# A change to a kernel

A Trainium2 kernel in raw Bass. Each change is traced through the code before it is run; then its result is given, and at the end why.

## The inputs

From the reference program:

~~~python
kernel_name = 'mk_flamingo_gated_d1_seqx_r4_fad4f6'
~~~

The reference program's inputs, by name, type and shape:

~~~text
x: float32 [8, 512, 256]
ctx_1024: float32 [8, 512, 256]
g_xattn: float32 [1]
g_ffn: float32 [1]
L0_ffn_wq: float32 [256, 256]
L0_ffn_wk: float32 [256, 256]
L0_ffn_wv: float32 [256, 256]
L0_ffn_wo: float32 [256, 256]
L0_ffn_w_router: float32 [256, 8]
L0_ffn_wg: float32 [8, 256, 704]
L0_ffn_wu: float32 [8, 256, 704]
L0_ffn_wd: float32 [8, 704, 256]
L0_ffn_g1: float32 [256]
L0_ffn_g2: float32 [256]
~~~

## The kernel

This version passes the check below. Parts that the changes do not touch are left out, as marked.

~~~python
from contextlib import ExitStack
import numpy as np
import concourse.bass as bass
from concourse import mybir
ALU = mybir.AluOpType
ACT = mybir.ActivationFunctionType
AX = mybir.AxisListType
F32, BF16, F32R = mybir.dt.float32, mybir.dt.bfloat16, mybir.dt.float32r
I32, U32 = mybir.dt.int32, mybir.dt.uint32
P = 128
B, S, D = 8, 512, 256
H, DH = 16, 16
E, F = 8, 704
QT = S // P
DC = D // P
HG = 4
MAX_RING = 3
G = H // HG
KROWS = 6 * DH
STACK_LOADS = 6
NEGROWS = 3
DX = D + 2
T = B * S
NT = T // P
CAP = T + P
# ... lines 26 to 32 stand in the diff
OWNERS = 4
WG, WD = DC * F, FC * D
WALL = 2 * WG + WD
SCALE = float(DH) ** -0.5
MASKED = -3.0e38
LAST = B - 1
VALUES_AT = 1
UNITS = [("cross", 0), ("cross", 1)] + [unit for b in range(B - 2) for unit in (("cross", b + 2), ("own", b))] + [("own", B - 2), ("own", B - 1)]
UNIT_OF = {unit: u for u, unit in enumerate(UNITS)}
class Step:
    def __init__(self, i):
        self.i = i
    def half(self, n):
        u = 2 * (self.i + 1) + n
        return (*UNITS[u], u) if 0 <= u < len(UNITS) else None
    def wait(self, eng, sem, v):
        if v > 0:
            eng.wait_ge(sem, v)
    def max_of(self, s):
        u = self.half(s // 4)
        return u and (*u, s % 4)
    def main_of(self, s):
        n, g = [(-1, 2), (-1, 3), (0, 0), (0, 1), (0, 2), (0, 3), (1, 0), (1, 1)][s]
        u = self.half(n)
        return u and (*u, g)
    def tail_of(self, s):
        return self.main_of(s - 1) if s else Step(self.i - 1).main_of(7)
    def neg_of(self, s):
        return self.max_of(s - 1) if s else Step(self.i - 1).max_of(7)
STEPS = range(-1, B)
def is_self(which):
    return which != "cross"
def value_tile(which, b):
    return "own" if (which, b) == ("cross", 1) or is_self(which) and b != LAST - 1 else "cross"
def run_steps(eng, body):
    for i in STEPS:
        body(Step(i))
def at(i, *units):
    return tuple(128 * i + u for u in units)
def stage(i, s):
    return 8 * i + s
BATCHES = range(B)
REGULAR_OWN = range(1, LAST - 1)
X_STATS = {b: at(b - 4, 68) if b > 2 else at(-1, 36) for b in range(2, B)}
X_TURNS = {1: at(-1, 2, 6), 2: at(-1, 50, 54), 3: at(0, 44, 48), **{b: at(b - 3, 4, 8) for b in range(4, B)}}
C_TURNS = {1: at(-1, 10, 14), 2: at(-1, 66, 70), 3: at(0, 52, 56), **{b: at(b - 3, 18, 22) for b in range(4, B)}}
X1_SUMS = {b: at(b - 2, 112, 128) for b in BATCHES} | {0: at(-1, 112, 114), 1: at(0, 46, 48), LAST: at(LAST - 2, 112, 114)}
X1_ENDS = {b: at(b - 1, 4) for b in BATCHES} | {0: at(-1, 116), 1: at(0, 50), LAST: at(LAST - 2, 116)}
HN1_ROWS = {b: at(b - 1, 20) for b in BATCHES} | {0: at(0, 0), 1: at(0, 60), LAST: at(LAST - 1, 0)}
HN1_TURNS = {b: at(b - 1, 72, 76) for b in REGULAR_OWN} | {0: at(0, 4, 8), LAST - 1: at(LAST - 2, 44, 48), LAST: at(LAST - 1, 4, 8)}
Q_HALVES = {b: at(b - 1, 81, 87) for b in REGULAR_OWN} | {0: at(0, 12, 17), LAST - 1: at(LAST - 2, 72, 77), LAST: at(LAST - 1, 12, 17)}
K_HALVES = {b: at(b - 1, 105, 116) for b in REGULAR_OWN} | {0: at(0, 22, 27), LAST - 1: at(LAST - 2, 82, 87), LAST: at(LAST - 1, 22, 27)}
V_HALVES = {b: at(b, 33, 38) for b in BATCHES} | {LAST - 1: at(LAST - 2, 118, 123), LAST: at(LAST - 1, 33, 38)}
ATT_TURNS = {b: at(b + 1, 52, 56) for b in BATCHES} | {LAST - 1: at(LAST - 1, 114, 118), LAST: at(LAST, 48, 52)}
WO_HALVES = {b: at(b + 1, 60, 66) for b in BATCHES} | {LAST - 1: at(LAST - 1, 122, 128), LAST: at(LAST, 56, 61)}
H_SUMS = {b: at(b + 1, 63, 69) for b in BATCHES} | {LAST - 1: at(LAST - 1, 125, 131), LAST: at(LAST, 59, 64)}
H_SQUARES = {b: at(b + 1, 71) for b in BATCHES} | {LAST - 1: at(LAST, 5), LAST: at(LAST, 66)}
HN2_TURNS = {b: at(b + 1, 93, 97) for b in BATCHES} | {LAST - 2: at(LAST - 1, 90, 94), LAST - 1: at(LAST, 18, 22), LAST: at(LAST, 78, 82)}
LOGITS = {b: at(b + 1, 101) for b in BATCHES} | {LAST - 2: at(LAST - 1, 98), LAST - 1: at(LAST, 27), LAST: at(LAST, 87)}
CHOICES = {b: at(b + 1, 103, 105, 107) for b in BATCHES} | {LAST - 2: at(LAST - 1, 100, 102, 104), LAST - 1: at(LAST, 29, 31, 33),
                                                          LAST: at(LAST, 89, 91, 93)}
RANKS = {b: at(b + 1, 112) for b in BATCHES} | {LAST - 2: at(LAST - 1, 107), LAST - 1: at(LAST, 36), LAST: at(LAST, 96)}
PLACES = {b: at(b + 1, 115, 117, 121) for b in BATCHES} | {LAST - 2: at(LAST - 1, 109, 110, 111), LAST - 1: at(LAST, 39, 40, 41),
                                                         LAST: at(LAST, 98, 99, 100)}
# ... lines 97 to 110 left out
def pieces_in(st):
    count = lambda n: PIECES_IN_STEP.get(n // 8, (0, 0, 0, 2, 2, 1, 1, 2))[n % 8]
    done = sum(count(n) for n in range(stage(-1, 0), st))
    return range(done, done + count(st))
def times(table, width=1):
    return {u + w: (b, c, w) for b, row in table.items() for c, u in enumerate(row) for w in range(width)}
def due(table, unit):
    rows = ((b, row if isinstance(row, tuple) else (row,)) for b, row in sorted(table.items()))
    return [(b, c) for b, row in rows for c, st in enumerate(row) if st == unit]
def aux_turns():
    named = (("x", X_TURNS), ("c", C_TURNS), ("hn1", HN1_TURNS), ("q", Q_HALVES), ("k", K_HALVES), ("v", V_HALVES),
             ("att", ATT_TURNS), ("wo", WO_HALVES), ("hn2", HN2_TURNS), ("lg", LOGITS), ("rank", RANKS))
    begun = sorted((u, (name, b, c)) for name, table in named for b, row in table.items() for c, u in enumerate(row))
    assert len({u for u, _ in begun}) == len(begun)
    return {use: n for n, (_, use) in enumerate(begun)}
AUX_TURN = aux_turns()
def parts_order(ahead, name):
    o = (0, 2)["qk".index(name)]
    fills = [(ahead[b], "x" if name == "q" else "c", b) for b in ahead] + [(ROTATE_STAGES[b][o], "oq" if name == "q" else "ok", b) for b in BATCHES]
    return [(kind, b) for _, kind, b in sorted(fills)]
PARTS_ORDER = {"q": parts_order({0: stage(-2, 0), **X_STAGE}, "q"), "k": parts_order({0: stage(-2, 0), **C_STAGE}, "k")}
def parts_made(name, b, c, n):
    by_halves = name[0] == "o" or b == 0
    return b * 6 + 3 * c + n + 1 if by_halves else b * 6 + 2 * (n + 1)
def reads_before(step, s, kind):
    of = Step.tail_of if kind == "tail" else Step.neg_of
    cur, s = step, s - 1
    while True:
        while s >= 0:
            u = of(cur, s)
            if u:
                return u[2] * G + u[3] + 1
            s -= 1
        if cur.i <= -2:
            return 0
        cur, s = Step(cur.i - 1), 7
def host_constants():
    p = np.arange(P)
    upper = np.where(p[None, :] > p[:, None], MASKED, 0.0)
    squares = np.stack([
        np.eye(P),
        upper,
        upper.T,
        (p[:, None] < p[None, :]) * 1.0,
        np.ones((P, P)),
    ], 1).astype(np.float32)
    inv_freq = 1.0 / 10000.0 ** (np.arange(0, DH, 2, dtype=np.float32) / DH)
    freqs = np.einsum("i,j->ij", np.arange(S, dtype=np.float32), inv_freq)
    emb = np.concatenate([freqs, freqs], -1)
    sign = np.where(np.arange(DH) < DH // 2, -1.0, 1.0).astype(np.float32)
    rope = np.stack([np.tile(np.cos(emb).T, (P // DH, 1)), np.tile((np.sin(emb) * sign).T, (P // DH, 1))], 1)
    small = np.zeros((P, 2 * E + QT), np.float32)
    small[:, :E] = np.arange(E)
    small[:, E:2 * E] = np.arange(E) * CAP
    small[:, 2 * E:] = p[:, None] + P * np.arange(QT)[None, :]
    return squares, rope.astype(np.float32), small
def table_constants():
    return np.repeat(np.arange(TILES, dtype=np.float32), E)[None]
def flamingo_block(nc, x, ctx, g_xattn, g_ffn, wq, wk, wv, wo, w_router, wg, wu, wd, g1, g2, out):
    squares, rope, small = host_constants()
    c_squares = nc.inline_tensor(squares, "c_squares").ap()
# ... lines 172 to 178 stand in the diff
    parts_d = {(a, o): scratch(f"parts_{a}_{o}", (B, 3, DH, H, S), BF16) for a in ("cross", "own") for o in "qk"}
    kept_d = scratch("kept", (B, 2, P, QT, D))
    rows_in = scratch("rows_in", (ROWS, DX))
    w_split = scratch("w_split", (E, P, 2, WALL))
    x_d = x.rearrange("b (t p) d -> b p t d", p=P)
    ctx_d = ctx.rearrange("b (t p) d -> b p t d", p=P)
    out_d = out.rearrange("b (t p) d -> b p t d", p=P)
    out_rows = out.rearrange("b s d -> (b s) d")
    outer = ExitStack()
    with outer:
        def sb(name, shape, dt=F32, stack=None):
            return (stack or outer).enter_context(nc.sbuf_tensor(name, list(shape), dt))
        def sem(name, stack=None):
            return (stack or outer).enter_context(nc.semaphore(name))
        ident = sb("ident", (P, P))
        small_sb = sb("small_sb", (P, 2 * E + QT))
        iota_e, region_e = small_sb[:, 0:E], small_sb[:, E:2 * E]
        gate = sb("gate", (P, 2))
        g1_sb, g2_sb = sb("g1_sb", (P, DC)), sb("g2_sb", (P, DC))
        count = sb("count", (P, E))
        def one(name, *shape, dt=F32):
            return sb(name, (1, *shape), dt)
        expert_i, row_i, w_off = (one(n, TILES, dt=I32) for n in ("expert_i", "row_i", "w_off"))
        old_i = [one(f"old_i{n}", TILES, dt=I32) for n in range(2)]
        cum_i, pad_i = one("cum_i", E, dt=I32), one("pad_i", E, dt=I32)
        padding = sb("padding", (P, DX))
        with ExitStack() as st:
            def s1(name, *shape, dt=F32):
                return sb(name, (P, *shape), dt, st)
            squares_sb = s1("squares_sb", 5, P)
            squares_b = s1("squares_b", 5, P, dt=BF16)
            ident_b, mask_qk, mask_kq, before_b, ones_b = (squares_b[:, n, :] for n in range(5))
            rope_sb = s1("rope_sb", 2, S)
            w_sb = {n: s1("sb_" + n, DC, D) for n in ("wq", "wk", "wv", "wo")}
            wr_sb = s1("wr_sb", DC, E)
            gates_in = sb("gates_in", (1, 2), F32, st)
            half = s1("half", 2 * QT)
            q_stack = [s1(f"q_stack{g}", HG, S, dt=BF16) for g in range(G)]
            k_stack = [s1(f"k_stack{g}", HG, S, dt=BF16) for g in range(G)]
            probs = s1("probs", 2, HG, S)
            v_of = {"cross": s1("v_cross", QT, H, 32), "own": s1("v_own", QT, H, 32)}
            x_in, ctx_in = s1("x_in", QT, D), s1("ctx_in", QT, D)
            xq = s1("xq", QT, D)
            x1, xn, hn1 = s1("x1", QT, D), s1("xn", QT, D), s1("hn1", QT, D)
            att = {"cross": s1("att_cross", QT, D), "own": s1("att_own", QT, D)}
            hn1_t, flat_q, flat_k = s1("hn1_t", DC, S), s1("flat_q", DC, S), s1("flat_k", DC, S)
            turned = {"q": s1("turned_q", DC, S), "k": s1("turned_k", DC, S)}
            with_cos = {"q": s1("with_cos_q", DC, S), "k": s1("with_cos_k", DC, S)}
            rest = s1("rest", DC, S)
            parts = {"q": s1("parts_q", 3, DC, S, dt=BF16), "k": s1("parts_k", 3, DC, S, dt=BF16)}
            out_t = s1("out_t", S)
            own_t = s1("own_t", DC, S)
            kept = s1("kept_sb", 2, QT, D)
            h, base = s1("h", QT, D), s1("base_sb", QT, D)
            hn2 = [s1("hn2_0", QT, DX), s1("hn2_1", QT, DX)]
            hn2_t = own_t
            w_in, w_parts = s1("w_in", F), s1("w_parts", 2, F, dt=F32R)
# ... lines 236 to 238 left out
            neg_rows = sb("neg_rows", (NEGROWS * HG * QT, P), BF16, st)
# ... lines 240 to 244 left out
            sq, ss = s1("sq", D), s1("ss", QT)
# ... lines 246 to 253 left out
            def bank(name, dt=F32, n=512):
                return st.enter_context(nc.psum_tensor(name, [P, n], dt))
            max_ps = [bank(f"max_ps{n}") for n in range(MAX_RING)]
            key_ps = [bank("key_ps0"), bank("key_ps1")]
            pv_ps, turn_ps = bank("pv_ps"), bank("turn_ps")
            aux = bank("aux")
            turn_b = turn_ps[:, :].bitcast(BF16)
            names = """ld_id ld_sq ld_gate ld_const ld_w ld_pad ready_c ready_b ready_k ready_v wq_scaled gate_mm gate_act first_full first_free
# ... lines 262 to 268 left out
            m = {n: sem("s_" + n, st) for n in names}
            s_stack = [sem(f"s_stack{g}", st) for g in range(G)]
# ... lines 271 to 303 left out
            def values_read(eng, which, b):
                u = UNIT_OF[which, b]
                users = [n for n, unit in enumerate(UNITS[:u]) if value_tile(*unit) == value_tile(which, b)]
                if users:
                    eng.wait_ge(m["pv_mm"], (users[-1] + 1) * (G * 16))
            block = st.enter_context(nc.Block())
            @block.sync
            def _(sp):
# ... lines 312 to 340 left out
                def store_part(o, name, b, c, part):
                    over(sp, m[name + "_parts"], parts_made(name, b, c, part))
                    dst = parts_d["own" if name[0] == "o" else "cross", o][b][part, :, c * 8:(c + 1) * 8, :]
                    sp.dma_start(dst.rearrange("d h t -> h d t"), parts[o][:, part, c, :]).then_inc(m[f"{name}_st{c}"], 16)
# ... lines 345 to 467 left out
                for e in range(E):
                    at_ = sp.value_load(pad_i[0:1, e:e + 1], min_val=0, max_val=ROWS - P)
                    sp.dma_start(rows_in[bass.ds(at_, P), :], padding[:, :]).then_inc(m["pad"], 16)
# ... lines 471 to 476 left out
            def _(pe):
                mm = nc.tensor.matmul
                tr = nc.tensor.transpose
                def max_unit(step, unit, qt, hd):
# ... lines 481 to 488 left out
                    ps = max_ps[(n * 16 + j) % MAX_RING]
                    r = mm(ps[:, 0:keys], q_stack[g][0:KROWS, hd, qt * P:(qt + 1) * P], k_stack[g][0:KROWS, hd, 0:keys],
                           start=True, stop=not own)
                    if own:
                        r = mm(ps[:, qt * P:keys], ident_b, mask_qk, start=False, stop=True)
                    r.then_inc(m["max_mm"], 1)
                def key_unit(step, unit, kt, hd):
# ... lines 496 to 503 left out
                    ps = key_ps[j % 2]
                    r = mm(ps[:, q0:S], k_stack[g][0:KROWS + NEGROWS, hd, kt * P:(kt + 1) * P],
                           q_stack[g][0:KROWS + NEGROWS, hd, q0:S], start=True, stop=not own)
                    if own:
                        r = mm(ps[:, q0:q0 + P], ident_b, mask_kq, start=False, stop=True)
                    r.then_inc(m["key_mm"], 1)
                def value_unit(step, unit, kt, hd):
# ... lines 511 to 522 left out
                    mm(pv_ps[32 * hd:32 * hd + 32, q0:S], v_of[value_tile(which, b)][:, kt, g * HG + hd, :],
# ... lines 524 to 551 left out
                def project(name, b, o, c, w, src):
                    if c == 0:
                        aux_turn(pe, name, b, o)
                    r = mm(aux[:, :], w[:, c, o * P:(o + 1) * P], src[:, c, :], start=(c == 0), stop=(c == DC - 1))
                    if c == DC - 1:
                        r.then_inc(m["aux_full"], 1)
                def project_rows(name, b, t, src, w):
                    if t % 2 == 0:
                        aux_turn(pe, name, b, t // 2)
                    for c in range(DC):
                        r = mm(aux[:, (t % 2) * D:(t % 2 + 1) * D], src[:, c, t * P:(t + 1) * P], w[:, c, :],
# ... lines 563 to 568 left out
                def extra(u):
# ... lines 570 to 608 left out
                    if u in logits:
                        b, _, _ = logits[u]
                        aux_free(pe, "hn2", b, DC - 1)
                        for t in range(QT):
                            for c in range(DC):
                                r = mm(aux[:, t * E:(t + 1) * E], hn2_t[:, c, t * P:(t + 1) * P], wr_sb[:, c, :],
                                       start=(c == 0), stop=(c == DC - 1))
                        r.then_inc(m["aux_full"], 1)
                    if u in ranks:
# ... lines 618 to 620 left out
                        for t in range(QT + 1):
                            for s_ in range(min(t + 1, QT)):
                                r = mm(aux[:, t * E:(t + 1) * E], before_b if s_ == t else ones_b, hot_b[:, s_, :],
# ... lines 624 to 646 left out
                for n, (name, c) in enumerate(FIRST_TURNS):
# ... lines 648 to 657 left out
                mm(turn_ps[:, 0:2], squares_sb[0:1, 4, :], gates_in[0:1, 0:2], start=True, stop=True).then_inc(m["gate_mm"], 1)
# ... lines 659 to 664 left out
            def _(act):
# ... lines 666 to 676 left out
                def evacuate(name, b, c, dst, scale=1.0):
                    aux_full(act, name, b, c)
                    plain = isinstance(scale, float)
                    act.activation(dst[:, c, :], aux[:, :], ACT.Copy if plain else ACT.Identity, scale=scale if plain else scale[:, c:c + 1])\
# ... lines 681 to 752 left out
                for n, (name, c) in enumerate(FIRST_TURNS):
# ... lines 754 to 756 left out
                act.wait_ge(m["gate_mm"], 1)
# ... lines 758 to 760 left out
            def _(dve):
# ... lines 762 to 765 left out
                v.memset(padding[:, D:D + 1], float(T))
                v.memset(padding[:, D + 1:DX], 0.0)
                v.memset(padding[:, 0:D], 0.0).then_inc(m["ready_v"], 1)
# ... lines 769 to 778 left out
                def post_norm(step, unit):
# ... lines 780 to 793 left out
                    dst = att[kind][:, :, g * HG * DH:(g + 1) * HG * DH].rearrange("p t (h d) -> p t h d", d=DH)
                    rc = recip[:, :].rearrange("p (t h e) -> p t h e", h=HG, e=1).broadcast_to([P, QT, HG, DH])
                    v.tensor_tensor(dst, src, rc, ALU.mult).then_inc(m["post_norm"], 1)
                def split(src, dst, c, rest_, done, n):
                    v.tensor_copy(dst[:, 0, c, :], src[:, c, :]).then_inc(m[done], 1)
                    dve.wait_ge(m[done], n + 1)
                    chain.link(v.tensor_tensor(rest_[:, c, :], src[:, c, :], dst[:, 0, c, :], ALU.subtract))
                    v.tensor_copy(dst[:, 1, c, :], rest_[:, c, :]).then_inc(m[done], 1)
                    dve.wait_ge(m[done], n + 2)
                    v.tensor_tensor(dst[:, 2, c, :], rest_[:, c, :], dst[:, 1, c, :], ALU.subtract).then_inc(m[done], 1)
                    dve.wait_ge(m[done], n + 3)
                def rotation(o, b, c):
# ... lines 806 to 808 left out
                    v.tensor_tensor(with_cos[o][:, c, :], aux[:, :], rope_sb[:, 0, :], ALU.mult).then_inc(m["rope_cos"], 1)
# ... lines 810 to 817 left out
                def choose(b, c):
                    if c == 0:
# ... lines 820 to 826 left out
                        v.tensor_tensor(gap[:, :].rearrange("p (t e) -> p t e", e=1), top[:, :, 1:2], top[:, :, 0:1], ALU.subtract)\
# ... lines 828 to 841 left out
                def place(b, c):
# ... lines 843 to 853 left out
                    if c == 1:
                        for k in range(2):
                            r = v.tensor_tensor(picked[:, k, :, :], where[:, :, :], hot[:, k, :, :], ALU.mult)
# ... lines 857 to 860 left out
                    if c == 2:
# ... lines 862 to 864 left out
                        chain.link(v.tensor_tensor(mix[:, 1, :], mix[:, 0, :], e_gap[:, :], ALU.mult))
                        v.tensor_copy(hn2[b % 2][:, :, D:D + 1], token[:, :].rearrange("p (t e) -> p t e", e=1))
                        chain.link(v.tensor_scalar(weight[:, :, :].rearrange("p a b -> p (a b)"),
                                                   mix[:, :, :].rearrange("p a b -> p (a b)"), gate[:, 1:2], None, ALU.mult))
                        v.tensor_scalar(token[:, :], token[:, :], float(S), None, ALU.add).then_inc(m["route"], 1)
                def extra(u):
# ... lines 871 to 905 left out
                    if u in x1_sums:
                        b, c, n = x1_sums[u]
                        if n == 0:
# ... lines 909 to 913 left out
                            chain.link(v.scalar_tensor_tensor(out=x1[:, two, :], in0=att["cross"][:, two, :], scalar=gate[:, 0:1],
                                                              in1=x1[:, two, :], op0=ALU.mult, op1=ALU.add))
# ... lines 916 to 925 left out
                def table(v, chain):
# ... lines 927 to 944 left out
                    link(v.tensor_tensor_scan(cum, ones_e, full_f, 0.0, ALU.mult, ALU.add))
# ... lines 946 to 951 left out
                    link(v.tensor_scalar(skip, full_f, -float(P), float(CAP), ALU.mult, ALU.add))
                    link(v.tensor_tensor(among, wide(skip), passed, ALU.mult))
                    link(v.tensor_reduce(row_f, among, op=ALU.add, axis=AX.X))
                    link(v.tensor_scalar(float_f, tile_no[:, :, 0:1].rearrange("p t e -> p (t e)"), float(P), None, ALU.mult))
                    link(v.tensor_tensor(row_i[:, :], row_f, float_f, ALU.add))
                    link(v.tensor_tensor(among, wide(full_f), passed, ALU.mult))
                    link(v.tensor_reduce(start_f, among, op=ALU.add, axis=AX.X))
                    for n in range(2):
# ... lines 960 to 962 left out
                        link(v.tensor_scalar(old_i[n][:, :], float_f, 16.0, 16.0, ALU.mult, ALU.add))
                    link(v.tensor_scalar(int_a, expert_i[:, :], 1, None, ALU.bitwise_and))
                    link(v.tensor_copy(float_f, int_a))
                    link(v.tensor_scalar(w_off[:, :], float_f, float(2 * WALL), None, ALU.mult))
# ... lines 967 to 1000 left out
            def _(pool):
                g_ = nc.gpsimd
                chain = Chain(pool, m["pool"])
                for n, kind in enumerate(("cross", "own")):
# ... lines 1005 to 1012 left out
                def split(o, name, src, b, cs=None, src_read=None):
                    done, dst = name + "_parts", parts[o]
# ... lines 1015 to 1017 left out
                    p_ = [pick(dst[:, n, :, :]) for n in range(3)]
# ... lines 1019 to 1021 left out
                    g_.tensor_scalar(p_[0], s_, 1.0, 0.0, ALU.mult, ALU.add).then_inc(m[done], by)
                    pool.wait_ge(m[done], n + by)
                    left = g_.tensor_tensor(r, s_, p_[0], ALU.subtract)
# ... lines 1025 to 1029 left out
                    g_.tensor_scalar(p_[1], r, 1.0, 0.0, ALU.mult, ALU.add).then_inc(m[done], by)
                    pool.wait_ge(m[done], n + 2 * by)
                    g_.tensor_tensor(p_[2], r, p_[1], ALU.subtract).then_inc(m[done], by)
                    pool.wait_ge(m[done], n + 3 * by)
                def load_piece(n):
                    e, k = n // len(pieces), n % len(pieces)
                    w_, row, many, _, width = pieces[k]
                    n_rows = min(many * P, w_.shape[1] - row)
                    rows_ = min(P, n_rows)
                    g_.dma_start(w_in[0:rows_, 0:width].rearrange("p (n f) -> p n f", n=many),
                                 w_[e][row:row + n_rows, :].rearrange("(n p) f -> p n f", p=rows_)).then_inc(m["w_in_ld"], 16)
                def split_piece(n):
                    e, k = n // len(pieces), n % len(pieces)
                    _, _, _, at_, width = pieces[k]
                    over(pool, m["w_in_ld"], (n + 1) * 16)
                    over(pool, m["w_part_st"], n * 16)
                    chain.link(g_.tensor_scalar(w_parts[:, 0, 0:width], w_in[:, 0:width], 1.0, 0.0, ALU.mult, ALU.add))
                    chain.link(g_.tensor_tensor(w_parts[:, 1, 0:width], w_in[:, 0:width], w_parts[:, 0, 0:width], ALU.subtract))
                    if n < E * len(pieces) - 1:
                        load_piece(n + 1)
                    g_.dma_start(w_split[e][:, :, at_:at_ + width], w_parts[:, :, 0:width].bitcast(F32)).then_inc(m["w_part_st"], 16)
                def rsqrt(dst, src, scale, eps):
                    chain.link(g_.tensor_scalar(tmp_r[:, :].rearrange("p (a b) -> p a b", b=1), src, scale, eps, ALU.mult, ALU.add))
                    return g_.tensor_tensor(dst, tmp_r[:, :], half[:, 0:QT], ALU.pow)
                def less(k, mv):
                    chain.link(g_.tensor_scalar(less_mean[:, k, :].rearrange("p (a b) -> p a b", b=1), mv[:, :, 0:1], -1.0, 0.0, ALU.mult, ALU.add))
                def normalise(k, dst, src, rstd, done):
                    for t in range(QT):
                        r = g_.tensor_scalar(dst[:, t, :], src[:, t, :], less_mean[:, k, t:t + 1], rstd[:, t:t + 1], ALU.add, ALU.mult)
                    r.then_inc(m[done], 1)
                def split_neg(step, unit):
# ... lines 1061 to 1065 left out
                    chain.link(g_.tensor_scalar(part(0), src, 1.0, 0.0, ALU.mult, ALU.add))
                    chain.link(g_.tensor_tensor(rest_, src, part(0), ALU.subtract))
                    chain.link(g_.tensor_scalar(part(1), rest_, 1.0, 0.0, ALU.mult, ALU.add))
                    g_.tensor_tensor(part(2), rest_, part(1), ALU.subtract).then_inc(m["neg_split"], 1)
                def rotate(b, k):
# ... lines 1071 to 1073 left out
                    chain.link(g_.tensor_tensor(turned[o][:, c, :], turned[o][:, c, :], rope_sb[:, 1, :], ALU.mult))
# ... lines 1075 to 1084 left out
                def values(b):
                    values_read(pool, "cross", b)
                    pool.wait_ge(m["ctx_ld"], (b + 1) * 16)
                    g_.tensor_scalar(v_of[value_tile("cross", b)][:, :, :, 0:DH].rearrange("p t h d -> p (t h) d"),
                                     ctx_in[:, :, :].rearrange("p t (h d) -> p (t h) d", d=DH), 1.0, 0.0, ALU.mult, ALU.add)\
                        .then_inc(m["v_cross"], 1)
                def hn2_rows(b):
                    pool.wait_ge(m["h_sq"], (b + 1) * QT)
                    over(pool, m["h_norm"], b)
                    rsqrt(r_h[:, :], ss[:, :].rearrange("p (a b) -> p a b", b=1), 1.0 / D, 1e-6).then_inc(m["h_rstd"], 1)
# ... lines 1095 to 1098 left out
                    for t in range(QT):
                        r = g_.tensor_scalar(hn2[b % 2][:, t, 0:D], h[:, t, :], r_h[:, t:t + 1], 0.0, ALU.mult, ALU.add)
                    r.then_inc(m["h_norm"], 1)
                def base_rows(b):
# ... lines 1103 to 1105 left out
                    chain.link(g_.tensor_scalar(base[:, :, :], h[:, :, :], gate[:, 1:2], 0.0, ALU.mult, ALU.add))
                    g_.tensor_tensor(base[:, :, :], base[:, :, :], kept[:, 0, :, :], ALU.add).then_inc(m["h_base"], 1)
                def x1_rows(b):
# ... lines 1109 to 1113 left out
                    chain.link(g_.tensor_tensor(tmp_r[:, :], var, r_1[:, 0:QT], ALU.mult))
                    chain.link(g_.tensor_tensor(tmp_r[:, :], tmp_r[:, :], r_1[:, 0:QT], ALU.mult))
# ... lines 1116 to 1118 left out
                def scatter(b, k):
# ... lines 1120 to 1122 left out
                    chain.link(g_.tensor_copy(hn2[b % 2][:, :, D + 1:DX], weight[:, k, :].rearrange("p (t e) -> p t e", e=1)))
                    for t in range(QT):
                        g_.indirect_dma_start(
                            out=rows_in, out_offset=bass.IndirectOffsetOnAxis(ap=pos_i[:, k * QT + t:k * QT + t + 1], axis=0),
# ... lines 1127 to 1134 left out
                        for b, k in due(SCATTER_STAGES, now):
                            scatter(b, k)
                        if s == 0:
                            for b, k in due(ROTATE_STAGES, now):
                                rotate(b, k)
                        for b, _ in due(XN_STAGE, now):
                            x1_rows(b)
                        if s:
                            for b, k in due(ROTATE_STAGES, now):
                                rotate(b, k)
                        for b, _ in due(X_STAGE, now):
                            aux_free(pool, "x", b, DC - 1)
                            split("q", "x", flat_q, b)
                        for b, _ in due(C_STAGE, now):
                            aux_free(pool, "c", b, DC - 1)
                            split("k", "c", flat_k, b)
                        for b, _ in due(BASE_STAGE, now):
                            base_rows(b)
                        for b, _ in due(V_STAGE, now):
                            values(b)
                        ng = Step(step.i + 1).neg_of(0) if s == 7 else step.neg_of(s + 1)
                        for n in pieces_in(now)[:-1]:
                            split_piece(n)
                        if ng:
                            split_neg(step, ng)
                        for n in pieces_in(now)[-1:]:
                            split_piece(n)
                x_rows(0)
                aux_free(pool, "c", 0, 1)
                pool.wait_ge(m["c_parts"], 3)
                split("k", "c", flat_k, 0, 1)
                values(0)
                x_rows(1)
                pool.wait_ge(m["ld_w"], 16 * 5)
                flat_w = w_sb["wq"][:, :, :].rearrange("p c n -> p (c n)")
                g_.tensor_scalar(flat_w, flat_w, SCALE, 0.0, ALU.mult, ALU.add).then_inc(m["wq_scaled"], 1)
                load_piece(0)
                run_steps(pool, body)
                pool.wait_ge(m["scat"], B * 2 * QT * 16)
                pool.wait_ge(m["w_part_st"], E * len(pieces) * 16)
        with ExitStack() as st:
            def s2(name, *shape, dt=F32):
                return sb(name, (P, *shape), dt, st)
            weights = s2("weights", 2 * 2 * WALL, dt=F32R)
            rows_sb = [s2("rows0", DX), s2("rows1", DX)]
            rows_t = s2("rows_t", 2, DC, P, dt=F32R)
            silu, hidden, hidden_t = s2("silu", F), s2("hidden", FP), s2("hidden_t", 2, FC, P, dt=F32R)
            whose = [s2(f"whose{n}", 1, dt=I32) for n in range(OWNERS)]
            weight = [s2(f"row_weight{n}", 1) for n in range(OWNERS)]
            so_far = [s2(f"so_far{n}", D) for n in range(2)]
            part = [s2(f"part{n}", D) for n in range(2)]
# ... lines 1186 to 1199 stand in the diff
                return 16 * (j // 2 + 2)
            def wait(eng, s_, v):
                if v > 0:
                    eng.wait_ge(s_, v)
            @block.sync
            def _(sp):
                def load_expert(e, par):
                    dst = weights[:, par * 2 * WALL:(par + 1) * 2 * WALL].rearrange("p (a n) -> p a n", a=2)
# ... lines 1208 to 1213 stand in the diff
                for e in range(2, E):
                    done = sp.value_load(cum_i[0:1, e - 2:e - 1], min_val=1, max_val=TILES + 1)
                    sp.wait_ge(m["y_done"], done)
                    sp.wait_ge(m["w_ld"], e * W_LOADS)
                    load_expert(e, e % 2)
            @block.gpsimd
            def _(pool):
                g_ = nc.gpsimd
                for n in range(2):
                    g_.dma_start(so_far[n][:, :], out_rows[0:P, :]).then_inc(far_st[n], 16)
                def fetch(j):
                    old = [pool.value_load(old_i[n][0:1, j:j + 1], min_val=16, max_val=stored(TILES)) for n in range(2)]
                    pool.wait_ge(m["owner"], j + 1)
                    pool.wait_ge(far_st[0], old[0])
                    pool.wait_ge(far_st[1], old[1])
                    g_.indirect_dma_start(out=so_far[j % 2][:, :], out_offset=None, in_=out_rows,
                                          in_offset=bass.IndirectOffsetOnAxis(ap=whose[j % OWNERS][:, 0:1], axis=0),
                                          bounds_check=T - 1, oob_is_err=False).then_inc(far_ld[j % 2], 16)
                def add_up(j):
                    pool.wait_ge(m["y_done"], j + 2)
                    pool.wait_ge(far_ld[j % 2], landed(j))
                    if j >= 2:
                        pool.wait_ge(far_st[j % 2], stored(j - 2))
                    g_.tensor_tensor(more[j % 2][:, :], part[j % 2][:, :], so_far[j % 2][:, :], ALU.add).then_inc(m["added"], 1)
                def store(j):
                    pool.wait_ge(m["added"], j + 1)
                    g_.indirect_dma_start(out=out_rows, out_offset=bass.IndirectOffsetOnAxis(ap=whose[j % OWNERS][:, 0:1], axis=0),
                                          in_=more[j % 2][:, :], in_offset=None,
                                          bounds_check=T - 1, oob_is_err=False).then_inc(far_st[j % 2], 16)
                fetch(0)
                for j in range(TILES):
                    add_up(j)
                    store(j)
                    if j < TILES - 1:
                        fetch(j + 1)
                for n in range(2):
                    pool.wait_ge(far_st[n], stored(TILES - 1 if TILES % 2 != n else TILES - 2))
            @block.vector
            def _(dve):
                v = nc.vector
                def owner(j):
                    wait(dve, x_ld[j % 2], landed(j))
                    if j >= OWNERS:
                        dve.wait_ge(far_st[j % 2], stored(j - OWNERS))
                    v.tensor_copy(whose[j % OWNERS][:, :], rows_sb[j % 2][:, D:D + 1])
                    v.tensor_copy(weight[j % OWNERS][:, :], rows_sb[j % 2][:, D + 1:DX]).then_inc(m["owner"], 1)
                def rows_low(j):
                    dve.wait_ge(m["x_ev"], j * DC + DC)
                    for c in range(DC):
                        v.scalar_tensor_tensor(out=rows_t[:, 1, c, :], in0=rows_ps[:, c * P:(c + 1) * P], scalar=g2_sb[:, c:c + 1],
                                               in1=rows_t[:, 0, c, :], op0=ALU.mult, op1=ALU.subtract).then_inc(m["x_lo"], 1)
                def weighted(j):
                    dve.wait_ge(m["y_mm"], j + 1)
# ... lines 1267 to 1293 stand in the diff
            @block.scalar
            def _(act):
                def load(j):
                    at = act.value_load(row_i[0:1, j:j + 1], min_val=0, max_val=ROWS - P)
# ... lines 1298 to 1304 stand in the diff
                load(1)
# ... lines 1306 to 1316 stand in the diff
                        act.wait_ge(m["owner"], j + 1)
                        load(j + 2)
                    wait(act, m["y_mm"], j)
                    hi = hidden_t[:, 0, :, :]
                    for n, (k0, k1) in enumerate(((0, 4), (4, FC))):
                        act.wait_ge(m["hid_tr"], j * 2 + (n + 1))
                        act.activation(hi[:, k0:k1, :].rearrange("p k t -> p (k t)"), hid_ps[n][:, 0:(k1 - k0) * P], ACT.Copy).then_inc(m["hid_hi"], 1)
            @block.tensor
            def _(pe):
                mm, tr = nc.tensor.matmul, nc.tensor.transpose
                def reg(tab, j, most_):
                    return pe.value_load(tab[0:1, j:j + 1], min_val=0, max_val=most_)
                def turn_rows(j):
                    wait(pe, m["x_ev"], j * DC)
                    wait(pe, m["x_lo"], j * DC)
                    pe.wait_ge(x_ld[j % 2], landed(j))
                    for c in range(DC):
# ... lines 1334 to 1360 stand in the diff
                            r.then_inc(m["hid_tr"], 1)
                def down(j):
                    off = reg(w_off, j, 2 * WALL)
                    pe.wait_ge(m["y_done"], j + 1)
# ... lines 1365 to 1373 stand in the diff
                    if j:
                        turn_hidden(j - 1)
                    up(j)
                    if j < TILES - 1:
                        turn_rows(j + 1)
                    if j:
                        down(j - 1)
                turn_hidden(TILES - 1)
                down(TILES - 1)
_INS = ["x", "ctx_1024", "g_xattn", "g_ffn", "L0_ffn_wq", "L0_ffn_wk", "L0_ffn_wv", "L0_ffn_wo", "L0_ffn_w_router",
        "L0_ffn_wg", "L0_ffn_wu", "L0_ffn_wd", "L0_ffn_g1", "L0_ffn_g2"]
def kernel(**inputs):
    import concourse.bacc as bacc
    from concourse.bass_utils import run_bass_kernel_spmd
    nc = bacc.Bacc("TRN2", target_bir_lowering=False, num_devices=1)
    arrays, args = {}, []
    for name in _INS:
        a = np.ascontiguousarray(inputs[name])
        arrays[f"in_{name}"] = a
        args.append(nc.dram_tensor(f"in_{name}", a.shape, mybir.dt.from_np(a.dtype), kind="ExternalInput").ap())
    out = nc.dram_tensor("out_0", (B, S, D), F32, kind="ExternalOutput").ap()
    flamingo_block(nc, *args, out)
    r = run_bass_kernel_spmd(nc, [arrays], core_ids=[0])
    return r.results[0]["out_0"]
~~~

## The check

Each version is built for the chip and then run in the instruction-level simulator with its race detector on. The run must end, and the outputs must be finite and agree with the reference within bounds. A version can fail by a data race, a semaphore race, a deadlock, NaN or inf, wrong values, a read of memory that it has not written, or a refusal by the build. The simulator fills memory that was never written with NaN and refuses most reads of bytes that still belong to an earlier tile.

## Change 1, to the kernel above

~~~diff
--- before.py
+++ after.py
@@ -26,7 +26,9 @@
 TILES = 2 * T // P + E - 1
 SPARE = TILES - 2 * T // P
 ROWS = E * CAP + SPARE * P
-FH = F // 2
+CHUNKS = ((0, 512), (512, 1024), (1024, 2 * F))
+UP_RING = 4
+SEEN = CHUNKS[1][1] - F
 FC = (F + P - 1) // P
 FP = FC * P
 TAIL = F - (FC - 1) * P
@@ -172,7 +174,7 @@
     c_rope = nc.inline_tensor(rope, "c_rope").ap()
     c_small = nc.inline_tensor(small, "c_small").ap()
     c_table = nc.inline_tensor(table_constants(), "c_table").ap()
-    pieces = [(w_, c * P, 1, n * WG + c * F, F) for n, w_ in enumerate((wg, wu)) for c in range(DC)]
+    pieces = [(w_, c * P, 1, (2 * c + n) * F, F) for n, w_ in enumerate((wg, wu)) for c in range(DC)]
     pieces += [(wd, k * P, 2, 2 * WG + k * D, 2 * D) for k in (0, 2)] + [(wd, k * P, 1, 2 * WG + k * D, D) for k in (4, 5)]
     def scratch(name, shape, dt=F32):
         return nc.dram_tensor(name, shape, dt, kind="Internal").ap()
@@ -1186,14 +1188,16 @@
             more = [s2(f"more{n}", D) for n in range(2)]
             def bank(name):
                 return st.enter_context(nc.psum_tensor(name, [P, 512], F32))
-            gate_ps, up_ps = [bank("gate_ps0"), bank("gate_ps1")], [bank("up_ps0"), bank("up_ps1")]
+            up_ps = [bank(f"up_ps{n}") for n in range(UP_RING)]
             rows_ps, y_ps = bank("rows_ps"), bank("y_ps")
             hid_ps = [bank("hid_ps0"), bank("hid_ps1")]
-            m = {n: sem("t_" + n, st) for n in """begun w_ld x_tr x_ev x_lo gate_mm up_mm silu hid
+            m = {n: sem("t_" + n, st) for n in """begun w_ld x_tr x_ev x_lo up_mm silu hid
                 hid_tr hid_hi hid_lo y_mm y_done owner added""".split()}
             x_ld, far_ld, far_st = ([sem(f"t_{k}{n}", st) for n in range(2)] for k in ("x_ld", "far_ld", "far_st"))
             block = st.enter_context(nc.Block())
-            W_LOADS = 3 * 16
+            W_LOADS = 4 * 16
+            def chunk(j, k):
+                return up_ps[(len(CHUNKS) * j + k) % UP_RING]
             def landed(j):
                 return 16 * (j // 2 + 1)
             def stored(j):
@@ -1208,6 +1212,7 @@
                     last = 2 * WG + (FC - 1) * D
                     for rows_, part_ in ((P, slice(0, 2 * WG)), (P, slice(2 * WG, last)), (TAIL, slice(last, WALL))):
                         sp.dma_start(dst[0:rows_, :, part_].bitcast(F32), w_split[e][0:rows_, :, part_]).then_inc(m["w_ld"], 16)
+                    sp.dma_start(dst[TAIL:P, 0, last:WALL].bitcast(F32), w_split[e][0:TAIL, 0, last:WALL]).then_inc(m["w_ld"], 16)
                 load_expert(0, 0)
                 sp.wait_ge(m["w_ld"], W_LOADS)
                 load_expert(1, 1)
@@ -1267,27 +1272,29 @@
                     dve.wait_ge(m["owner"], j + 1)
                     wait(dve, m["added"], j - 1)
                     v.tensor_scalar(part[j % 2][:, :], y_ps[:, 0:D], weight[j % OWNERS][:, 0:1], None, ALU.mult).then_inc(m["y_done"], 1)
-                v.memset(weights[:, :].rearrange("p (b n) -> p b n", b=4)[TAIL:P, :, WALL - D:WALL].bitcast(F32), 0.0)
-                v.memset(hidden[:, F:FP], 0.0).then_inc(m["begun"], 1)
+                v.memset(weights[:, :].rearrange("p (b a n) -> p b a n", a=2, b=2)[TAIL:P, :, 1, WALL - D:WALL].bitcast(F32), 0.0).then_inc(m["begun"], 1)
                 v.memset(silu[:, 0:1], 0.0).then_inc(m["y_done"], 1)
                 owner(0)
                 rows_low(0)
                 for j in range(TILES):
                     wait(dve, m["hid_tr"], j * 2)
-                    for n in range(2):
-                        dve.wait_ge(m["silu"], j * 2 + (n + 1))
-                        dve.wait_ge(m["up_mm"], j * 2 + (n + 1))
-                        v.tensor_tensor(hidden[:, n * FH:(n + 1) * FH], silu[:, n * FH:(n + 1) * FH], up_ps[n][:, 0:FH], ALU.mult)\
-                            .then_inc(m["hid"], 1)
+                    dve.wait_ge(m["silu"], j * 2 + 2)
+                    dve.wait_ge(m["up_mm"], j * 3 + 2)
+                    v.tensor_tensor(hidden[:, 0:SEEN], silu[:, 0:SEEN], chunk(j, 1)[:, 512 - SEEN:512], ALU.mult).then_inc(m["hid"], 1)
+                    dve.wait_ge(m["up_mm"], j * 3 + 3)
+                    v.tensor_tensor(hidden[:, SEEN:F], silu[:, SEEN:F], chunk(j, 2)[:, 0:F - SEEN], ALU.mult)
+                    v.tensor_tensor(hidden[:, F:FP], silu[:, F - TAIL:F], chunk(j, 2)[:, F - TAIL - SEEN:F - SEEN], ALU.mult).then_inc(m["hid"], 1)
                     if j < TILES - 1:
                         rows_low(j + 1)
                     if j:
                         weighted(j - 1)
                     hi, lo = hidden_t[:, 0, :, :], hidden_t[:, 1, :, :]
-                    for n, (k0, k1) in enumerate(((0, 4), (4, FC))):
-                        dve.wait_ge(m["hid_hi"], j * 2 + (n + 1))
-                        v.tensor_tensor(lo[:, k0:k1, :].rearrange("p k t -> p (k t)"), hid_ps[n][:, 0:(k1 - k0) * P],
-                                        hi[:, k0:k1, :].rearrange("p k t -> p (k t)"), ALU.subtract).then_inc(m["hid_lo"], 1)
+                    dve.wait_ge(m["hid_hi"], j * 2 + 1)
+                    v.tensor_tensor(lo[:, 0:4, :].rearrange("p k t -> p (k t)"), hid_ps[0][:, :],
+                                    hi[:, 0:4, :].rearrange("p k t -> p (k t)"), ALU.subtract).then_inc(m["hid_lo"], 1)
+                    dve.wait_ge(m["hid_hi"], j * 2 + 2)
+                    v.tensor_tensor(lo[:, 4, :], hid_ps[1][:, 0:P], hi[:, 4, :], ALU.subtract)
+                    v.tensor_tensor(hi[TAIL:P, FC - 1, :], hid_ps[1][TAIL:P, P:2 * P], hi[TAIL:P, FC - 1, :], ALU.subtract).then_inc(m["hid_lo"], 1)
                     if j < TILES - 1:
                         owner(j + 1)
                 weighted(TILES - 1)
@@ -1298,7 +1305,7 @@
                     act.dma_start(rows_sb[j % 2][:, :], rows_in[bass.ds(at, P), :]).then_inc(x_ld[j % 2], 16)
                 def rows(j):
                     act.wait_ge(m["x_tr"], j + 1)
-                    wait(act, m["up_mm"], j * 2)
+                    wait(act, m["up_mm"], j * 3)
                     for c in range(DC):
                         act.activation(rows_t[:, 0, c, :], rows_ps[:, c * P:(c + 1) * P], ACT.Identity, scale=g2_sb[:, c:c + 1]).then_inc(m["x_ev"], 1)
                 load(0)
@@ -1306,11 +1313,11 @@
                 rows(0)
                 for j in range(TILES):
                     wait(act, m["hid"], j * 2)
-                    for n in range(2):
-                        act.wait_ge(m["gate_mm"], j * 2 + (n + 1))
-                        if j == 0 and n == 0:
+                    for k, (f0, f1) in enumerate(((0, 512), (512, F))):
+                        act.wait_ge(m["up_mm"], j * 3 + (k + 1))
+                        if j == 0 and k == 0:
                             act.wait_ge(m["y_done"], 1)
-                        act.activation(silu[:, n * FH:(n + 1) * FH], gate_ps[n][:, 0:FH], ACT.Silu).then_inc(m["silu"], 1)
+                        act.activation(silu[:, f0:f1], chunk(j, k)[:, 0:f1 - f0], ACT.Silu).then_inc(m["silu"], 1)
                     if j < TILES - 1:
                         rows(j + 1)
                     if j < TILES - 2:
@@ -1334,27 +1341,33 @@
                         r = tr(rows_ps[:, c * P:(c + 1) * P], rows_sb[j % 2][:, c * P:(c + 1) * P], ident[:, :])
                     r.then_inc(m["x_tr"], 1)
                 PASSES = ((0, 0), (0, 1), (1, 0))
+                def free(q):
+                    j, k = divmod(q, len(CHUNKS))
+                    if q >= 0 and k < 2:
+                        pe.wait_ge(m["silu"], j * 2 + (k + 1))
+                    if q >= 0 and k:
+                        pe.wait_ge(m["hid"], j * 2 + k)
                 def up(j):
                     e, off = reg(expert_i, j, E - 1), reg(w_off, j, 2 * WALL)
                     pe.wait_ge(m["w_ld"], e * W_LOADS + W_LOADS)
                     pe.wait_ge(m["x_ev"], j * DC + DC)
                     pe.wait_ge(m["x_lo"], j * DC + DC)
-                    for at, ps, used, done in ((0, gate_ps, "silu", "gate_mm"), (WG, up_ps, "hid", "up_mm")):
-                        for n in range(2):
-                            wait(pe, m[used], (j - 1) * 2 + (n + 1))
-                            for c in range(DC):
-                                for a, w_ in PASSES:
-                                    r = mm(ps[n][:, 0:FH], rows_t[:, a, c, :], weights[:, bass.ds(off + (w_ * WALL + at + c * F + n * FH), FH)],
-                                           start=(c == 0 and (a, w_) == PASSES[0]), stop=(c == DC - 1 and (a, w_) == PASSES[-1]))
-                            r.then_inc(m[done], 1)
+                    for k, (n0, n1) in enumerate(CHUNKS):
+                        free(3 * j + k - UP_RING)
+                        ps = chunk(j, k)[:, 0:n1 - n0]
+                        for c in range(DC):
+                            for a, w_ in PASSES:
+                                r = mm(ps, rows_t[:, a, c, :], weights[:, bass.ds(off + (w_ * WALL + c * 2 * F + n0), n1 - n0)],
+                                       start=(c == 0 and (a, w_) == PASSES[0]), stop=(c == DC - 1 and (a, w_) == PASSES[-1]))
+                        r.then_inc(m["up_mm"], 1)
                 def turn_hidden(j):
                     wait(pe, m["hid_hi"], j * 2)
                     wait(pe, m["hid_lo"], j * 2)
                     pe.wait_ge(m["begun"], 1)
                     for k in range(FC):
-                        if k * P + P <= FH and k == 0:
+                        if k == 0:
                             pe.wait_ge(m["hid"], j * 2 + 1)
-                        if k * P + P > FH and (k - 1) * P + P <= FH:
+                        if k * P + P > SEEN and (k - 1) * P + P <= SEEN:
                             pe.wait_ge(m["hid"], j * 2 + 2)
                         r = tr(hid_ps[k // 4][:, (k % 4) * P:(k % 4 + 1) * P], hidden[:, k * P:(k + 1) * P], ident[:, :])
                         if k == 3 or k == FC - 1:
@@ -1365,9 +1378,9 @@
                     for k in range(FC):
                         if k in (0, 4):
                             pe.wait_ge(m["hid_lo"], j * 2 + (1 if k == 0 else 2))
-                        for a, w_ in PASSES:
+                        for a, w_ in PASSES if k < FC - 1 else PASSES[0:2]:
                             r = mm(y_ps[:, 0:D], hidden_t[:, a, k, :], weights[:, bass.ds(off + (w_ * WALL + 2 * WG + k * D), D)],
-                                   start=(k == 0 and (a, w_) == PASSES[0]), stop=(k == FC - 1 and (a, w_) == PASSES[-1]))
+                                   start=(k == 0 and (a, w_) == PASSES[0]), stop=(k == FC - 1 and w_ == 1))
                     r.then_inc(m["y_mm"], 1)
                 turn_rows(0)
                 for j in range(TILES):
~~~

### Trace

1. Hunks in order.
 - Constants: `FH` goes; `CHUNKS`, `UP_RING=4` and `SEEN=1024-704=320` arrive.
 - `pieces`: gate/up columns move from `n*WG+c*F` to `(2c+n)*F` in `w_split`.
 - Banks: `gate_ps`/`up_ps` pairs become `up_ps[0..3]`; semaphore `gate_mm` goes; `W_LOADS` 48→64; `chunk(j,k)` added.
 - SP: a fourth DMA per expert writes weights partitions 64..127, a=0, columns 4096..4352.
 - DVE: the memset is limited to a=1 and the `hidden[:, F:FP]` memset goes; the product is made in three ops; the low part of hidden_t k=5 goes into `hi[64:128]`.
 - ACT: `up_mm` counts ×3; silu is made in ranges 0:512 and 512:704.
 - PE: `free(q)`, three chunks per tile, new `hid` wait points, two passes at k=5 in `down`.

2. Numbers: F=704, FC=6, FP=768, TAIL=64, WG=1408, WD=1536, WALL=4352. `last` = 2816+1280 = 4096 = WALL−D, so memset and DMA columns agree.

3. Weight layout. Row block c holds gate at c·1408 and up at c·1408+704. `up` reads `c * 2 * F + n0`. Chunk 0 is gate 0..511. Chunk 1 is gate 512..703 in bank columns 0..191 and up 0..319 in columns 192..511. Chunk 2 is up 320..703 in columns 0..383. The largest index is 8704+4352+2816=15872, below 17408. Each chunk holds at most 512 fp32, one bank.

4. Do the readers use those columns? ACT k=0 reads 512 columns into silu[0:512]; k=1 reads `[:, 0:192]` into silu[512:704]. DVE reads `chunk(j, 1)[:, 192:512]` for hidden[0:320], then chunk 2 columns 0..383 for hidden[320:704]. The third op reads silu[640:704] and chunk 2 columns 320..383, so hidden[704:768] repeats hidden[640:704]. Widths are all 64 and the values match.

5. Is the removed zero padding of hidden missed? `hidden[:, F:FP]` is now written before the second `hid` increment of every tile. In `turn_hidden`, the second wait falls at k=2 (384>320, 256≤320). k=0,1 read columns 0..255, inside the first 320. k=5 reads 640..767 after `hid`≥2j+2, so no unwritten byte is read.

6. The unsignalled DVE ops: `hidden[:, SEEN:F]` and `lo[:, 4, :]` carry no increment; a later DVE op does. The Trainium skill states that the VectorE queue is strict FIFO, and its warning concerns a DVE op reading a preceding DVE result. Neither follower reads its predecessor: `hidden[:, F:FP]` reads silu and PSUM, and the k=5 subtraction reads hid_ps and hi from ACT. Completion of the last thus covers its elders on the one pipeline; `owner` likewise signals `whose` through its second copy.

7. Tail arithmetic. After ACT, hi[:,5,:] holds rounded hidden on partitions 0..63 and rounded duplicate on 64..127. DVE replaces 64..127 by `hid_ps[1][64:128, 128:256] - hi`, the low part. Pass (0,0) multiplies by weights a=0: partitions 0..63 high weights, 64..127 the same high weights from the new DMA. This gives hi·Whi + lo·Whi. Pass (0,1) uses a=1: low weights on 0..63, zeros on 64..127, giving hi·Wlo. These are the three old products. `stop` falls at k=5, w_=1, the last matmul. lo[:,5,:] is not written and `PASSES[0:2]` has a=0 only, so it is not read.

8. Memset view: `(b a n)`, a=2, `[TAIL:P, :, 1, ...]` leaves [64,2,256]: both parities, low plane. `load_expert` uses par outer, a inner, the same order. No DMA covers partitions 64..127 of those columns in a=1, so the zeros persist through expert 7. PE waits `begun`≥1 before any `down`. Partitions 64..127 of a=0 come from the fourth DMA, whose source `w_split[e][0:TAIL, 0, last:WALL]` is written by the k=5 piece (rows_=64).

9. `w_ld` counts. Four DMAs×16=64. Expert 0 waits 64, expert 1 starts after it, and e=2 waits 128. `up` waits 64(e+1). Expert e starts only after e·64 is full, so no partial increment can satisfy a wait. Overwrite for e≥2 follows `y_done` and thus all `down` reads of e−2. The four DMAs' destinations are disjoint.

10. Ring of four banks. `free(3j+k-4)`: j=0 gives −4..−2, j=1 k=0 gives −1, all skipped. j=1 k=1 gives q=0: silu≥1. j=1 k=2 gives q=1: silu≥2, hid≥1. j=2 k=0 gives q=2: hid≥2. For middle j=5, k=0: q=11, (3,2), hid≥8. Chunk 0 is read by ACT, chunk 1 by ACT and DVE, chunk 2 by DVE twice with the increment on the second. Every reader is covered.

11. Bank conflicts between ACT and DVE? DVE waits `silu`≥2j+2 before reading chunk 1, so ACT has left that bank. While DVE reads chunk(j,2), bank (3j+2)%4, ACT may next read chunk(j+1,0), bank (3j+3)%4: different. On hid_ps[1], DVE waits `hid_hi`≥2j+2 before either read. PE rewrites it only after `hid_lo`≥2j, carried by the last read. Banks total 4+1+1+2=8.

12. hidden_t hazards: ACT writes hi of tile j after `y_mm`≥j, after `down(j-1)`. DVE's in-place write follows ACT by `hid_hi`, and `down(j)` from k=4 follows `hid_lo`≥2j+2. Next ACT write follows `y_mm`≥j+1, so this new writer is ordered both ways. Its start partition is 64 for all operands, with one PSUM input.

13. Could the order lock? PE iteration j: turn_hidden(j−1) needs hid 2j, made after up(j−1). up(j) needs x_lo 2j+2, from rows_low(j) in DVE iteration j−1 before its `hid_hi` waits. Its free waits concern hid ≤2j−1 and silu ≤2j, already passed by then. ACT `rows(j+1)` needs up_mm 3j+3 and x_tr j+2, both ahead of `down(j-1)`. DVE weighted(j−1) needs y_mm j, and down(j−1) needs hid_lo 2j from DVE iteration j−1. At j=0, PE reaches turn_hidden(0) after up(0) and turn_rows(1). The last tile ends with turn_hidden, then down. No cycle.

14. silu reuse: ACT waits hid≥2j, signalled by the third op, the last silu reader. The `silu[:, 0:1]` memset is ordered by `y_done`≥1 at j=0, k=0. rows_t high is rewritten after up_mm≥3(j+1), three increments per tile, so all uses are over.

15. Leftover names: every stage-two line mentioning `FH`, `gate_ps` or `gate_mm` is in the diff as removed; stage-one lines with `gate_mm` have their own list.

16. Weighing: no fault was found. The riskiest new access is DVE's in-place write of `hi[TAIL:P, FC - 1, :]`, closed by `hid_hi`≥2j+2 before and `hid_lo`≥2j+2 at k=4 in `down` after. The forecast is that the version passes.

Verdict before the run: it passes the check (chance of passing: 90 in 100).

### Result

The version passed the check. It also gave the right result on a Trainium2 chip.

## Why change 1 passed

A near version failed with a data race:

~~~text
PsumBankConflict: PSUM bank conflict (core 0): Activation READ(up_ps1) and the earlier DVE READ(up_ps1) both use PSUM bank 1, partitions 0-31, and nothing orders them: the earlier instruction is DVE instruction #1648 and engine Activation is only synchronized with DVE instructions through #1647.
Prior Instruction I-22452 : DVE TensorTensor wait:S[t_up_mm]>=2 out=[dt.float32@hidden_set:[[768, 128], [1, 320]]] in=[dt.float32@silu_set:[[704, 128], [1, 320]], dt.float32@up_ps1_set+192:[[512, 128], [1, 320]]] op=AluOpType.mult  update:S[t_hid]++1
[cut]
~~~

From that version to this one:

~~~diff
--- before.py
+++ after.py
@@ -1279,8 +1279,7 @@
                 for j in range(TILES):
                     wait(dve, m["hid_tr"], j * 2)
-                    dve.wait_ge(m["silu"], j * 2 + 1)
+                    dve.wait_ge(m["silu"], j * 2 + 2)
                     dve.wait_ge(m["up_mm"], j * 3 + 2)
                     v.tensor_tensor(hidden[:, 0:SEEN], silu[:, 0:SEEN], chunk(j, 1)[:, 512 - SEEN:512], ALU.mult).then_inc(m["hid"], 1)
-                    dve.wait_ge(m["silu"], j * 2 + 2)
                     dve.wait_ge(m["up_mm"], j * 3 + 3)
                     v.tensor_tensor(hidden[:, SEEN:F], silu[:, SEEN:F], chunk(j, 2)[:, 0:F - SEEN], ALU.mult)
~~~

The easiest place to break is the shared bank of `chunk(j, 1)`. Gate columns 0..191 are read by ACT with `act.activation(silu[:, f0:f1], chunk(j, k)[:, 0:f1 - f0], ACT.Silu)`, and up columns 192..511 by DVE with `chunk(j, 1)[:, 512 - SEEN:512]`. The columns are disjoint, but the bank and partitions are the same.

The first product needs only silu[0:320], which the first `silu` increment already covers. The data dependency alone would therefore permit `silu` ≥ 2j+1. The line `dve.wait_ge(m["silu"], j * 2 + 2)` instead holds DVE until ACT's k=1 read has completed.

The near version waited for 2j+1 there and took the 2j+2 wait only after that product. Its message names a DVE TensorTensor reading `up_ps1_set+192` for 320 columns, with `t_up_mm` ≥ 2 (j=0), against an Activation READ of `up_ps1`. That is the k=1 activation, likely, since the message cuts off before printing it. Moving the wait orders the pair.

The rule comes from the message and from the Trainium skill's page "PSUM — Partial Sum Buffer": two engines may not access one bank and quadrant at once. Two reads count, and so do disjoint columns. In the other direction, ACT's next tile waits on `hid`.

The trace in hindsight. The forecast was right. Step 11 decided it: it asked about ACT and DVE in one bank and closed it with `silu` ≥ 2j+2.

Step 11 also has a false statement: "While DVE reads chunk(j,2), bank (3j+2)%4, ACT may next read chunk(j+1,0)". ACT's next tile starts with `wait(act, m["hid"], j * 2)`, which for tile j+1 is `hid` ≥ 2j+2. That increment comes only with the third product, after both DVE reads of chunk(j,2). Step 14 states this wait correctly. The conclusion of no conflict stands.

The pass settles for the check the doubts over unsignalled DVE operations, the ring and a deadlock. The chip run was also right.

To carry over. When a repacking puts operands of ScalarE and VectorE in one PSUM bank, check that a semaphore orders the two reads even if their columns are disjoint; a wait sized only to the data the consumer needs may be one increment short.
